# A change to a kernel

A Trainium2 kernel in raw Bass. Each change is traced through the code before it is run; then its result is given, and at the end why.

## The inputs

From the reference program:

~~~python
kernel_name = 'mk_flamingo_gated_d2_seqx_r8_0cca89'
~~~

The reference program's inputs, by name, type and shape:

~~~text
x: float32 [2, 512, 128]
ctx_1024: float32 [2, 32, 128]
mask_Bx1xSxS2_bk1: bool [2, 1, 512, 32]
g_xattn: float32 [2]
g_ffn: float32 [2]
L0_xattn_Wq: float32 [128, 128]
L0_xattn_bq: float32 [128]
L0_xattn_Wk: float32 [128, 128]
L0_xattn_bk: float32 [128]
L0_xattn_Wv: float32 [128, 128]
L0_xattn_bv: float32 [128]
L0_xattn_Wo: float32 [128, 128]
L0_xattn_bo: float32 [128]
L0_ffn_gamma1: float32 [128]
L0_ffn_Wq: float32 [128, 128]
L0_ffn_bq: float32 [128]
L0_ffn_Wdown: float32 [128, 64]
L0_ffn_bdown: float32 [64]
L0_ffn_Wup: float32 [64, 256]
L0_ffn_bup: float32 [256]
L0_ffn_Wo: float32 [128, 128]
L0_ffn_bo: float32 [128]
L0_ffn_gamma2: float32 [128]
L0_ffn_Wg: float32 [128, 8]
L0_ffn_bg: float32 [8]
L0_ffn_We: float32 [8, 128, 128]
L1_xattn_Wq: float32 [128, 128]
L1_xattn_bq: float32 [128]
L1_xattn_Wk: float32 [128, 128]
L1_xattn_bk: float32 [128]
L1_xattn_Wv: float32 [128, 128]
L1_xattn_bv: float32 [128]
L1_xattn_Wo: float32 [128, 128]
L1_xattn_bo: float32 [128]
L1_ffn_Wr: float32 [128, 64]
L1_ffn_br: float32 [64]
L1_ffn_Wup: float32 [64, 128, 32]
L1_ffn_bup: float32 [64, 32]
L1_ffn_Wgate: float32 [64, 128, 32]
L1_ffn_bgate: float32 [64, 32]
L1_ffn_Wdown: float32 [64, 32, 128]
L1_ffn_bdown: float32 [64, 128]
~~~

## The kernel

This version passes the check below. Parts that the changes do not touch are left out, as marked.

~~~python
from contextlib import ExitStack
import concourse.bass as bass
from concourse import mybir
ALU = mybir.AluOpType
ACT = mybir.ActivationFunctionType
AX = mybir.AxisListType
F32 = mybir.dt.float32
F32R = mybir.dt.float32r
U8 = mybir.dt.uint8
def at_least(eng, sem, value):
    if value > 0:
        eng.wait_ge(sem, value)
# ... lines 13 to 21 left out
def gated_layers(nc, a, out):
# ... lines 23 to 26 left out
    T = B * S
    P = 128
    NT = T // P
    TB = S // P
    L = a["L0_ffn_Wdown"].shape[1]
    E0 = a["L0_ffn_We"].shape[0]
    E1, _, EH = a["L1_ffn_Wup"].shape
    G = 64
    NG = T // G
    BUDGET = NG * 16
    NC = E1 * EH // P
    EC = P // EH
# ... lines 39 to 41 left out
    SC = float(HD) ** -0.5
    HALF = T // 2
    GH = HALF // G
    assert P == D and B == 2 and HALF == S == 512 and 2 * E1 == P and H * C == 512
    with ExitStack() as ctx:
# ... lines 47 to 52 left out
        def before(name, shape, dt=F32):
# ... lines 54 to 60 left out
        brow = sb("brow", [P, 8 * D + E0 + E1])
# ... lines 62 to 70 left out
        we = sb("we", [P, E0, D])
        wr = sb("wr", [P, E1])
        w_up_gate = sb("w_up_gate", [P, 2, E1, EH])
        wup, wgate = w_up_gate[:, 0], w_up_gate[:, 1]
        wdn = sb("wdn", [P, NC, D])
        bdn = sb("bdn", [P, 2, D])
        bug_in = sb("bug_in", [2 * NC, P])
        bug = sb("bug", [P, 2, NC])
# ... lines 79 to 88 left out
        less = sb("less", [P, HALF])
# ... lines 90 to 93 left out
        sel = sb("sel", [P, NC, P], F32R)
        halfcol = sb("halfcol", [P, 2])
        products = before("products", [P, 2, 2, H * H * HD])
        hg_high = sb("hg_high", [P, NC // 2, T])
        assert 2 * 2 * H * H * HD == NC // 2 * T
        hg_low = sb("hg_low", [P, NC // 2, T])
        early = hg_low[:, :, :].rearrange("p c t -> p (c t)")
        def hidden_values(c, b):
            return (hg_low, hg_high)[c // (NC // 2)][:, c % (NC // 2), b * HALF:(b + 1) * HALF]
        taken = [0]
        def shared(*dims):
# ... lines 105 to 109 left out
            assert taken[0] <= NC // 2 * T
# ... lines 111 to 114 left out
        wT = [sb(f"wT{l}", [P, 4, D]) for l in (0, 1)]
# ... lines 116 to 133 left out
        yT = sb("yT", [P, 3, 2, P])
# ... lines 135 to 142 left out
        oT = sb("oT", [P, 3, 2, D])
# ... lines 144 to 146 left out
        eB = sb("eB", [P, 2, H * H])
        xp = sb("xp", [P, 2, D])
        sq = sb("sq", [P, D])
        ssq = sb("ssq", [P, NT])
        lns = sb("lns", [P, NT])
        rms = sb("rms", [P, NT])
        h2 = sb("h2", [P, 2, D])
        h2T = sb("h2T", [P, P])
        gmx = sb("gmx", [P, NT])
        gex = sb("gex", [P, 2, E0])
        gsum = sb("gsum", [P, NT])
        grec = sb("grec", [P, NT])
        rmx = sb("rmx", [P, NT])
        rex = sb("rex", [P, 2, E1])
        rsum = sb("rsum", [P, NT])
        rrec = sb("rrec", [P, NT])
        rsc = sb("rsc", [P, TB, 2, E1])
        rT = sb("rT", [P, HALF])
        sorts = sb("sorts", [P, 2, HALF])
        sort = [sorts[:, i, :] for i in (0, 1)]
        gs = sb("gs", [P, GH])
        gmin = sb("gmin", [P, GH])
        allgs = sb("allgs", [P, 2 * HALF])
        small = sb("small", [P, 16, GH])
        tied = sb("tied", [P, 2, GH], mybir.dt.bfloat16)
        st2 = sb("st2", [P, 8])
        gt = sb("gt", [P, HALF])
        other = gt
        cum = sb("cum", [P, HALF])
        eq = sb("eq", [P, HALF])
        fs = sb("fs", [P, HALF])
        silu = sb("silu", [P, 4, HALF])
        e = (e0, silu[:, 0:2, :])
# ... lines 180 to 185 stand in the diff
        fsr = sb("fsr", [P, 2, HALF], F32R)
        hgate = allgs[:, :].rearrange("p (e d) -> p e d", e=E0)
        hgateT = gsb[:, 0:2, :].rearrange("p a t -> p (a t)")
        rden = sb("rden", [P, 2, TB])
        scale3 = sb("scale3", [P, 2, TB])
        fT = sb("fT", [P, T])
        diag = fT[:, :].rearrange("p (c q) -> p c q", c=GH)
        res = allgs[:, :].rearrange("p (t d) -> p t d", t=NT)
        pTA, pTB, pS0, pS1, pE0, pE1, pO, pW = [bank(n) for n in ("pTA", "pTB", "pS0", "pS1", "pE0", "pE1", "pO", "pW")]
        pS, pE = (pS0, pS1), (pE0, pE1)
        BC = (pS0, pS1, pTA, pTB)
        score_ps = pE1[:, 0:H * H]
        oraw = pE1[:, 2 * P:3 * P]
        xp_ps = pE1[:, 3 * P:4 * P]
        ld_x = [sem("ld_x0"), sem("ld_x1")]
        ld_ctx = sem("ld_ctx")
        ld_w = [[sem(f"ld_w{l}k"), sem(f"ld_w{l}qvo")] for l in (0, 1)]
        ld_gate = sem("ld_gate")
        ld_b = [sem("ld_b0"), sem("ld_b1")]
        ld_rows = [sem(f"ld_rows{k}") for k in range(3)]
        ld_mask = sem("ld_mask")
        ld_ffn0 = sem("ld_ffn0")
        ld_ffn1 = sem("ld_ffn1")
        ld_up = sem("ld_up")
        ld_bug = sem("ld_bug")
        stored = sem("stored")
        rows_zero = sem("rows_zero")
        eps_set = sem("eps_set")
        bdn_zero = sem("bdn_zero")
        consts = sem("consts")
        sel_done = sem("sel_done")
        pool_steps = sem("pool_steps")
        vec_steps = sem("vec_steps")
# ... lines 219 to 259 left out
        late_up_ps = sem("late_up_ps")
        late_gate_ps = sem("late_gate_ps")
        late_silu_done = sem("late_silu_done")
        late_gate_done = sem("late_gate_done")
# ... lines 264 to 275 left out
        allgs_done = sem("allgs_done")
# ... lines 277 to 313 left out
                CS7 CP4 CV6 DL3 CP5 DN4 CV7 CP6 DN5 DL4 CP7 DN6 DL5 DW3 DN7 DW4 DL6 DW5 DL7 DW6 DW7
            """,
            "gpsimd": """
                KB0 SC0 BN0 BN1 BQ0 BN2 BQ1 BA0 BA1 BN3 BQ2 BN4 BQ3 BA2 BN5 BA3 BQ4 CN0 BQ5 BA4 BN6 CN1 BA5 BQ6 BN7 CN2 BQ7
                BA6 CN3 BA7 CN4 CN5 CN6 CN7
            """,
        }
        ORDER = {engine: [word.partition("+") for word in words.split()] for engine, words in ORDER.items()}
        SPARE = {(word[:2], int(word[2:])): int(n) for word, _, n in ORDER["tensor"] if n}
        ORDER = {engine: [(word[:2], int(word[2:])) for word, _, _ in words] for engine, words in ORDER.items()}
        IN_BANK = {"TA": "AY AQ BY CY CQ DY", "TB": "SU AO BO BT CO", "S": "AS BK CS DL",
                   "E": "AT BX BZ CT", "O": "AV BM CV", "W": "SV AP BP BL CP"}
        place, use, uses = {}, {}, {}
        for group, steps_in in IN_BANK.items():
            names = ("S0", "S1") if group == "S" else (group,)
            for k, step in enumerate(s for s in ORDER["tensor"] if s[0] in steps_in.split()):
                place[step], use[step] = names[k % len(names)], k // len(names)
                uses[place[step]] = use[step] + 1
        filled = {name: sem(f"filled_{name}") for name in uses}
        emptied = {name: sem(f"emptied_{name}") for name in uses}
        score_bank = {"S0": pS0, "S1": pS1}
        bank_of = dict(score_bank, TA=pTA, TB=pTB, E=pE0, O=pO, W=pW)
        spare_values = ones[:, 0:256].bitcast(mybir.dt.bfloat16)
        def bank_free(pe, step, t):
            at_least(pe, emptied[place[step, t]], use[step, t])
        def in_bank(eng, step, t):
            if t >= 0:
                eng.wait_ge(filled[place[step, t]], use[step, t] + 1)
        def read_out(eng, step, t):
            eng.wait_ge(emptied[place[step, t]], use[step, t] + 1)
        LAST = 4
        def down_bank(b, j):
            if b == 0 or j < 2:
# ... lines 347 to 361 stand in the diff
        SCORE_PARTS = ((pTB, slice(0, 3 * P)), (pTA, slice(3 * P, TB * P)))
        SORT = []
        k = 2
        while k <= HALF:
            SORT.append((k, None))
            j = k // 4
            while j >= 1:
                SORT.append((k, j))
                j //= 2
            k *= 2
        MERGE = [(HALF, HALF // 2), (HALF, HALF // 4), (HALF, HALF // 8)]
        assert MERGE[-1][1] == G
        block = ctx.enter_context(nc.Block())
        @block.sync
        def _(sp):
            def col(name):
                return a[name].rearrange("(n a) -> n a", a=1)
            def row(name):
                return a[name].rearrange("(a n) -> a n", a=1)
            def attention_weight(l, i):
                sp.dma_start(w_in[l][:, i, :], a[f"L{l}_xattn_" + ("Wq", "Wk", "Wv", "Wo")[i]]).then_inc(
                    ld_w[l][int(i != 1)], 16)
            xr = a["x"].rearrange("b (t p) d -> p (b t) d", p=P)
            sp.dma_start(ctx_in[:, :], a["ctx_1024"].rearrange("b s d -> (b s) d")).then_inc(ld_ctx, 16)
            for i in (1, 0):
                attention_weight(0, i)
            sp.dma_start(x[:, 0:TB, :], xr[:, 0:TB, :]).then_inc(ld_x[0], 16)
            attention_weight(0, 2)
            attention_weight(0, 3)
            sp.dma_start(x[:, TB:NT, :], xr[:, TB:NT, :]).then_inc(ld_x[1], 16)
            for i in (1, 2, 0, 3):
                attention_weight(1, i)
            sp.dma_start(bcol[:, 2:3], col("L1_xattn_bq")).then_inc(ld_b[1], 16)
            sp.dma_start(bcol[:, 3:4], col("L1_xattn_bk")).then_inc(ld_b[1], 16)
            sp.wait_ge(rows_zero, 1)
            sp.dma_start(brow[0:1, BV1:BV1 + D], row("L1_xattn_bv")).then_inc(ld_rows[1], 16)
# ... lines 398 to 406 left out
            sp.dma_start(we[:, :, :], a["L0_ffn_We"].rearrange("e d f -> d e f")).then_inc(ld_ffn0, 16)
            for i, w in enumerate(("bup", "bgate")):
                sp.dma_start(bug_in[i * NC:(i + 1) * NC, :],
                             a["L1_ffn_" + w].rearrange("(c j) h -> c (j h)", j=EC)).then_inc(ld_bug, 16)
            for name, at, n in (("L0_ffn_bq", BQKV, D), ("L0_ffn_bo", BOF, D), ("L0_ffn_bg", BG, E0),
                                ("L1_xattn_bo", BO1, D), ("L1_ffn_br", BR, E1)):
                sp.dma_start(brow[0:1, at:at + n], row(name)).then_inc(ld_rows[2], 16)
# ... lines 414 to 416 left out
            sp.dma_start(wup[:, :, :], a["L1_ffn_Wup"].rearrange("e d h -> d e h")).then_inc(ld_up, 16)
            sp.dma_start(wgate[:, :, :], a["L1_ffn_Wgate"].rearrange("e d h -> d e h")).then_inc(ld_up, 16)
            sp.dma_start(wdn[:, :, :], a["L1_ffn_Wdown"].rearrange("(c j) h d -> (j h) c d", j=EC)).then_inc(ld_up, 16)
            sp.wait_ge(bdn_zero, 2)
            for b in range(2):
                sp.dma_start(bdn[b * E1:(b + 1) * E1, b, :], a["L1_ffn_bdown"]).then_inc(ld_up, 16)
# ... lines 423 to 428 left out
        def _(pool):
# ... lines 430 to 454 left out
            mask_from(swap[:, :], 0.0, (ALU.not_equal, 1.0, E1, [[-1, P]], 1), (ALU.not_equal, 1.0, -E1, [[-1, P]], 1))
            mask_from(samehalf[:, :].rearrange("p (b e) -> p b e", b=2), 1.0,
                      (ALU.is_ge, 0.0, 0, [[-E1, 2], [0, E1]], 1), (ALU.is_ge, 0.0, E1 - 1, [[E1, 2], [0, E1]], -1))
            mask_from(low2high[:, :].rearrange("p (b e) -> p b e", b=2), 1.0,
                      (ALU.is_ge, 0.0, E1 - 1, [[0, 2], [0, E1]], -1), (ALU.is_ge, 0.0, -1, [[1, 2], [0, E1]], 0))
# ... lines 460 to 464 left out
            mask_from(pair[:, :], 0.0, (ALU.not_equal, -0.5, 0, [[-1, P]], 1), (ALU.not_equal, -0.5, E1, [[-1, P]], 1),
                      (ALU.not_equal, -0.5, -E1, [[-1, P]], 1))
            mask_from(pair_eq[:, :], 0.0, (ALU.not_equal, -0.5, 0, [[-1, P]], 1), (ALU.not_equal, 0.5, E1, [[-1, P]], 1),
                      (ALU.not_equal, -0.5, -E1, [[-1, P]], 1))
            nc.gpsimd.memset(one_bf[:, :], 1.0)
            mask_from(halfcol[:, :], 1.0, (ALU.is_ge, 0.0, 0, [[-E1, 2]], 1), (ALU.is_ge, 0.0, E1 - 1, [[E1, 2]], -1))
            def scale_weights(_):
# ... lines 472 to 474 left out
                we2 = we[:, :, :].rearrange("p e f -> p (e f)")
# ... lines 476 to 508 left out
            for part in range(2):
                steps.wait()
                ins = nc.gpsimd.affine_select(out=spread_of, in_=spread_of.bitcast(F32), compare_op=ALU.not_equal, fill=1.0,
                                              base=-E1 * part, pattern=[[-EC, NC], [-1, EC], [0, EH]], channel_multiplier=1)
# ... lines 513 to 519 left out
        def _(act):
# ... lines 521 to 523 left out
            for i, g in enumerate(("g_xattn", "g_ffn")):
# ... lines 525 to 529 left out
            for name, at in (("L0_xattn_bv", BV0), ("L0_xattn_bo", BO0)):
                act.dma_start(brow[0:1, at:at + D], a[name].rearrange("(a n) -> a n", a=1)).then_inc(ld_rows[0], 16)
# ... lines 532 to 534 left out
            def setup0():
                act.wait_ge(setup_ps, 3)
                nc.scalar.activation(wT[0][:, 0, :], pE[0][:, 0:D], ACT.Copy).then_inc(wT_done, 1)
                nc.scalar.activation(wT[0][:, 2:4, :].rearrange("p i n -> p (i n)"), pE[0][:, D:3 * D],
# ... lines 539 to 542 left out
            def weights_ready(k):
                in_bank(act, "SU", k)
                if k == 0:
                    nc.scalar.activation(wT[1][:, 0:3, :].rearrange("p i n -> p (i n)"), pTB[:, P:P + 3 * D],
                                         ACT.Copy).then_inc(emptied["TB"], 1)
                elif k == 1:
                    steps.mark(nc.scalar.activation(wT[1][:, 3, :], pTB[:, P:2 * P], ACT.Copy))
                    act.wait_ge(ld_b[1], 32)
                    steps.mark(nc.scalar.mul(bqs[:, 1:2], bcol[:, 2:3], SC))
                    nc.scalar.activation(bug[:, :, :].rearrange("p i c -> p (i c)"), pTB[:, 2 * P:2 * P + 2 * NC],
                                         ACT.Copy).then_inc(emptied["TB"], 1)
                elif k == 2:
                    nc.scalar.activation(kT[1][:, :], pTB[:, P:P + B * C], ACT.Identity, bias=bcol[:, 3:4]).then_inc(kT_done[1], 1)
                    nc.scalar.activation(wdT[:, :], pTB[0:L, 2 * P:2 * P + D], ACT.Copy).then_inc(emptied["TB"], 1)
                elif k == 4:
                    kv = pTB[:, P:P + 2 * D].rearrange("p (g k d) -> p k g d", g=H, k=2)
# ... lines 559 to 562 left out
            def rstd_of(stage, t):
                n = stage * NT + t
                act.wait_ge(stats[stage], t + 1)
                logs = steps.mark(nc.scalar.activation(lnv[:, n:n + 1], mv[:, n, 1:2], ACT.Ln, bias=eps[:, 0:1]))
                steps.wait(logs)
                nc.scalar.activation(rstd[:, n:n + 1], lnv[:, n:n + 1], ACT.Exp, scale=-0.5).then_inc(rstd_done[stage], 1)
            def scales_b(t):
                n = NT + t
                act.wait_ge(stats[1], t + 1)
                log_u = steps.mark(nc.scalar.activation(lnu[:, t:t + 1], mv[:, n, 1:2], ACT.Ln, bias=eps[:, 1:2], scale=1.0 + 1e-6))
                log_v = steps.mark(nc.scalar.activation(lnv[:, n:n + 1], mv[:, n, 1:2], ACT.Ln, bias=eps[:, 0:1]))
# ... lines 574 to 578 left out
                nc.scalar.activation(ratio[:, t:t + 1], lnu[:, t:t + 1], ACT.Exp, bias=half_ln[:, t:t + 1],
                                     scale=0.5).then_inc(ratio_done, 1)
            def copy_yT(stage, t):
# ... lines 582 to 585 left out
                else:
                    in_bank(act, ("AQ", "BK", "CQ")[stage], t - 2)
                    dst = yT[:, stage, t % 2, :]
                nc.scalar.activation(dst, pTA[:, 0:P], ACT.Copy).then_inc(emptied["TA"], 1)
            def copy_q(l, t):
                in_bank(act, ("AQ", "CQ")[l], t)
                in_bank(act, ("AS", "CS")[l], t - 2)
                nc.scalar.activation(qT[:, l, t % 2, :], pTA[:, 256:256 + P], ACT.Identity,
                                     bias=bqs[:, l:l + 1], scale=SC).then_inc(emptied["TA"], 1)
# ... lines 595 to 601 left out
            def copy_oT(stage, t):
                in_bank(act, "ABC"[stage] + "O", t)
                in_bank(act, "ABC"[stage] + "P", t - 2)
                nc.scalar.activation(oT[:, stage, t % 2, :], pTB[:, 0:P], ACT.Copy).then_inc(emptied["TB"], 1)
# ... lines 606 to 615 left out
            def normalise_h2(t):
# ... lines 617 to 619 left out
                steps.mark(nc.scalar.activation(lns[:, t:t + 1], ssq[:, t:t + 1], ACT.Ln, bias=eps[:, 2:3], scale=1.0 / D))
# ... lines 621 to 625 left out
            def copy_h2T(t):
                in_bank(act, "BT", t)
                in_bank(act, "BL", t - 1)
                nc.scalar.activation(h2T[:, :], pTB[:, P:2 * P], ACT.Copy).then_inc(emptied["TB"], 1)
            def gate_exponentials(t):
                act.wait_ge(gmx_done, t + 1)
                nc.scalar.activation(gex[:, t % 2, :], pW[:, 256:256 + E0], ACT.Exp, bias=gmx[:, t:t + 1],
# ... lines 633 to 637 left out
                    ins = nc.scalar.activation(hgate[:, k, :], h2[:, t % 2, :], ACT.Copy, scale=gex[:, t % 2, k:k + 1])
                ins.then_inc(hgate_done[half], 1)
            def copy_hgT(half, t):
                in_bank(act, ("BX", "BZ")[half], t)
                in_bank(act, "BM", t - 1)
                nc.scalar.activation(hgateT[:, half * 512:(half + 1) * 512], pE0[:, :], ACT.Copy).then_inc(emptied["E"], 1)
            def router_exponentials(t):
                act.wait_ge(rmx_done, t + 1)
                at_least(act, rsc_done, t - 1)
                nc.scalar.activation(rex[:, t % 2, :], score_bank[place["DL", t]][:, 0:E1], ACT.Exp, bias=rmx[:, t:t + 1],
                                     accum_out=rsum[:, t:t + 1]).then_inc(emptied[place["DL", t]], 1)
            def rest_of_rstd(_):
                for t in range(TB, NT):
                    rstd_of(0, t)
            act.wait_ge(eps_set, 3)
            rstd_of(0, 0)
            setup0()
            for t in range(1, TB):
                rstd_of(0, t)
            for step, t in ORDER["scalar"]:
                {"XR": rest_of_rstd, "SU": weights_ready,
                 "AY": lambda t: copy_yT(0, t), "AQ": lambda t: copy_q(0, t), "AS": lambda t: exponentials(0, t),
                 "AT": lambda t: copy_eT(0, t), "AO": lambda t: copy_oT(0, t), "AP": scales_b,
                 "BY": lambda t: copy_yT(1, t), "BK": copy_qkv, "BR": head_exponentials, "BO": lambda t: copy_oT(1, t),
                 "BH": normalise_h2, "BT": copy_h2T, "BL": gate_exponentials,
                 "BF": lambda t: gate_inputs(0, t), "BG": lambda t: gate_inputs(1, t),
                 "BX": lambda t: copy_hgT(0, t), "BZ": lambda t: copy_hgT(1, t), "BM": lambda t: rstd_of(2, t),
                 "CY": lambda t: copy_yT(2, t), "CQ": lambda t: copy_q(1, t), "CS": lambda t: exponentials(1, t),
                 "CT": lambda t: copy_eT(1, t), "CO": lambda t: copy_oT(2, t), "CP": lambda t: rstd_of(3, t),
                 "DY": lambda t: copy_yT(3, t), "DL": router_exponentials}[step](t)
            for part, (bank, of) in enumerate(SCORE_PARTS):
                act.wait_ge(rT_ps, part + 1)
                nc.scalar.activation(rT[:, of], bank[:, of], ACT.Copy).then_inc(rT_done, 1)
# ... lines 671 to 679 stand in the diff
                at_least(act, hg_done, u - 3)
                nc.scalar.activation(silu[:, u % 4, :], pS[u % 2][:, :], ACT.Silu, bias=bug[:, 0, c:c + 1]).then_inc(silu_done, 1)
                if u == 2:
                    for bank, of in SCORE_PARTS:
# ... lines 684 to 690 stand in the diff
                nc.scalar.activation(allgs[:, at:at + n], bank[:, 0:n], ACT.Copy).then_inc(allgs_done, 1)
            act.wait_ge(allgs_done, 3)
            for i in range(BY_ACT):
                c = GH - BY_ACT + i
                steps.mark(nc.scalar.activation(larger_act[i], allgs[:, HALF:], ACT.Sign, bias=gs[:, c:c + 1], scale=-1.0))
                if i > 0:
                    steps.wait(steps.n - 1)
# ... lines 698 to 706 stand in the diff
        @block.tensor
        def _(pe):
            mm = nc.tensor.matmul
            transpose = nc.tensor.transpose
            def bias(dst, row):
                mm(dst, row0[:, :], row, start=True, stop=False)
            def values(l, b, dst):
                at = (BV0, BV1)[l]
                bias(dst, brow[:, at:at + D])
                return mm(dst, ctx4[:, b, :, :].rearrange("p j k -> p (j k)"), wT[l][:, 2, :], start=False, stop=True)
            pe.wait_ge(consts, 1)
            pe.wait_ge(ld_ctx, 16)
            transpose(pO[:, 0:B * C], ctx_in[:, :], ident[0:B * C, 0:B * C]).then_inc(setup_ps, 1)
            pe.wait_ge(ld_w[0][0], 16)
            transpose(pE1[:, 0:D], w_in[0][:, 1, :], ident[:, :]).then_inc(setup_ps, 1)
            pe.wait_ge(ctx_done, 2)
            pe.wait_ge(wk_done, 1)
            pe.wait_ge(ld_w[0][1], 48)
            for k, i in enumerate((0, 2, 3)):
                m = transpose(pE0[:, k * D:(k + 1) * D], w_in[0][:, i, :], ident[:, :])
            m.then_inc(setup_ps, 1)
            mm(pTA[:, 0:B * C], wT[0][:, 1, :], ctxT[:, :]).then_inc(setup_ps, 1)
            def keep_busy(step, t):
                if (step, t) in SPARE:
                    bank_free(pe, step, t)
                    for _ in range(SPARE[step, t]):
                        mm(bank_of[place[step, t]][:, :], spare_values[:, 0:P], spare_values)
            def values0(_):
                pe.wait_ge(ld_rows[0], 32)
                pe.wait_ge(consts, 2)
                pe.wait_ge(wT_done, 2)
                values(0, 0, pW[:, 0:D])
                values(0, 1, pW[:, D:2 * D]).then_inc(filled["W"], 1)
            def weights_ready(k):
                bank_free(pe, "SU", k)
                if k == 0:
                    pe.wait_ge(ld_w[1][0], 16)
                    pe.wait_ge(ld_w[1][1], 48)
                    for i in range(3):
                        m = transpose(pTB[:, P + i * D:P + (i + 1) * D], w_in[1][:, i, :], ident[:, :])
                elif k == 1:
                    pe.wait_ge(ld_bug, 32)
                    transpose(pTB[:, P:2 * P], w_in[1][:, 3, :], ident[:, :])
                    m = transpose(pTB[:, 2 * P:2 * P + 2 * NC], bug_in[:, :], ident[0:2 * NC, 0:2 * NC])
                elif k == 2:
                    read_out(pe, "SU", 0)
                    pe.wait_ge(ld_ffn0, 16 * 10)
                    mm(pTB[:, P:P + B * C], wT[1][:, 1, :], ctxT[:, :])
                    m = transpose(pTB[0:L, 2 * P:2 * P + D], fdown_in[:, :], ident[:, :])
                elif k == 3:
                    read_out(pe, "SU", 0)
                    pe.wait_ge(ld_rows[1], 16)
                    values(1, 0, pTB[:, P:P + D])
                    m = values(1, 1, pTB[:, P + D:P + 2 * D])
                elif k == 4:
                    read_out(pe, "SU", 2)
                    m = mm(pTB[:, P:P + 2 * D], wdT[:, :], fup_in[:, :])
                elif k == 5:
                    pe.wait_ge(ld_ffn0, 16 * 10)
                    m = mm(pTB[0:1, P:P + 2 * D], bdown_col[:, :], fup_in[:, :])
                m.then_inc(filled["TB"], 1)
            def transpose_y(stage, t):
# ... lines 769 to 773 left out
                transpose(pTA[:, 0:P], src, ident[:, :]).then_inc(filled["TA"], 1)
            def queries(l, t):
# ... lines 776 to 784 left out
                mm(pTA[:, 256:256 + P], wT[l][:, 0, :], yT[:, 2 * l, t % 2, :]).then_inc(filled["TA"], 1)
# ... lines 786 to 800 left out
            def attend(l, t):
# ... lines 802 to 807 left out
                for c in range(HC):
                    m = mm(pO[:, c * w9:(c + 1) * w9], eT[l][:, t % 2, c * P:(c + 1) * P],
                           vblk[l][:, b, c, :, :].rearrange("p j d -> p (j d)"))
                m.then_inc(filled["O"], 1)
            def transpose_o(stage, t):
# ... lines 813 to 817 left out
                transpose(pTB[:, 0:P], o[:, stage, t % 2, :], ident[:, :]).then_inc(filled["TB"], 1)
            def project_o(stage, t):
# ... lines 820 to 824 left out
                w = (wT[0][:, 3, :], fo[:, :], wT[1][:, 3, :])[stage]
                bias(pW[:, 0:D], brow[:, at:at + D])
                read_out(pe, step + "O", t)
                mm(pW[:, 0:D], oT[:, stage, t % 2, :], w, start=False, stop=True).then_inc(filled["W"], 1)
            def heads_qkv(t):
# ... lines 830 to 834 left out
                bias(bank[:, 0:3 * D], brow[:, BQKV:BQKV + 3 * D])
# ... lines 836 to 839 left out
                mm(bank[:, 0:3 * D], yT[:, 1, t % 2, :], wqkv[:, :], start=False, stop=True).then_inc(filled[place["BK", t]], 1)
            def transpose_h2(t):
                pe.wait_ge(h2_done, t + 1)
                bank_free(pe, "BT", t)
                transpose(pTB[:, P:2 * P], h2[:, t % 2, :], ident[:, :]).then_inc(filled["TB"], 1)
            def gate_logits(t):
                bank_free(pe, "BL", t)
                bias(pW[:, 256:256 + E0], brow[:, BG:BG + E0])
                read_out(pe, "BT", t)
                mm(pW[:, 256:256 + E0], h2T[:, :], wg[:, :], start=False, stop=True).then_inc(filled["W"], 1)
# ... lines 850 to 855 left out
            def experts(t):
                bank_free(pe, "BM", t)
                read_out(pe, "BX", t)
                read_out(pe, "BZ", t)
                for k in range(E0):
                    m = mm(pO[:, P:2 * P], hgateT[:, k * P:(k + 1) * P], we[:, k, :], start=k == 0, stop=k == E0 - 1)
                m.then_inc(filled["O"], 1)
            def router(t):
                bank = score_bank[place["DL", t]]
                bank_free(pe, "DL", t)
                bias(bank[:, 0:E1], brow[:, BR:BR + E1])
                read_out(pe, "DY", t)
                if t == 0:
                    pe.wait_ge(ld_ffn1, 16)
                mm(bank[:, 0:E1], yTD[:, t * P:(t + 1) * P], wr[:, :], start=False, stop=True).then_inc(filled[place["DL", t]], 1)
            for step, t in ORDER["tensor"]:
                keep_busy(step, t)
                {"SV": values0, "SU": weights_ready,
                 "AY": lambda t: transpose_y(0, t), "AQ": lambda t: queries(0, t), "AS": lambda t: scores(0, t),
                 "AT": lambda t: transpose_e(0, t), "AV": lambda t: attend(0, t), "AO": lambda t: transpose_o(0, t),
                 "AP": lambda t: project_o(0, t),
                 "BY": lambda t: transpose_y(1, t), "BK": heads_qkv, "BO": lambda t: transpose_o(1, t),
                 "BP": lambda t: project_o(1, t), "BT": transpose_h2, "BL": gate_logits,
                 "BX": lambda t: transpose_gated(0, t), "BZ": lambda t: transpose_gated(1, t), "BM": experts,
                 "CY": lambda t: transpose_y(2, t), "CQ": lambda t: queries(1, t), "CS": lambda t: scores(1, t),
                 "CT": lambda t: transpose_e(1, t), "CV": lambda t: attend(1, t), "CO": lambda t: transpose_o(2, t),
                 "CP": lambda t: project_o(2, t),
                 "DY": lambda t: transpose_y(3, t), "DL": router}[step](t)
            def transpose_scores(part, tiles):
                bank, of = SCORE_PARTS[part]
                pe.wait_ge(emptied[("TB", "TA")[part]], uses[("TB", "TA")[part]])
                pe.wait_ge(rsc_done, TB + of.stop // P)
                for j in tiles:
                    m = transpose(bank[:, j * P:(j + 1) * P], rsc[:, j, :, :].rearrange("p b e -> p (b e)"), ident[:, :])
                m.then_inc(rT_ps, 1)
# ... lines 891 to 905 stand in the diff
            transpose_scores(0, range(0, 3))
            transpose_scores(1, range(3, TB))
            for name, count in uses.items():
                pe.wait_ge(emptied[name], count)
            pe.wait_ge(oB_done, NT)
            pe.wait_ge(xp_copied, NT)
            pe.wait_ge(xp_done, NT)
            for u, (c, b) in enumerate(UNITS):
                at_least(pe, silu_done, u - 1)
                hidden_product(pS[u % 2][:, :], c, 0, b).then_inc(up_ps, 1)
                if u == 0:
                    continue
                at_least(pe, hg_done, u - 1)
# ... lines 919 to 925 stand in the diff
                    mm(pS[0][:, 0:columns], spare_values[:, 0:P], spare_values[:, 0:columns])
            pe.wait_ge(silu_done, len(UNITS))
# ... lines 928 to 942 stand in the diff
                else:
                    pe.wait_ge(compared_act, by_act + 1)
                    flags = larger_act[by_act]
# ... lines 946 to 954 stand in the diff
            keep_warm(2)
            pe.wait_ge(pick_vec, 2)
            tie, incl = tied[:, 0, :], tied[:, 1, :]
            mm(pW[:, 0:GH], upto[:, :], tie, start=True, stop=False)
            mm(pW[:, 0:GH], samehalf[:, :], incl, start=False, stop=False)
            mm(pW[:, 0:GH], low2high[:, :], incl[:, GH - 1:GH].to_broadcast([P, GH]), start=False, stop=True).then_inc(pick_ps, 1)
            keep_warm(4)
            pe.wait_ge(pick_vec, 3)
            mm(pO[:, 256:258], swap[:, :], st2[:, 2:4]).then_inc(pick_ps, 1)
            keep_warm(6)
            pe.wait_ge(pick_vec, 5)
# ... lines 966 to 976 stand in the diff
                if c == 0:
                    pe.wait_ge(fs_done, 2 * (b + 1))
                mm(BC[u % 4][:, :], sel[:, c, :], fsr[:, b, :]).then_inc(bc_ps, 1)
            for u in range(4):
                spread(u)
            for u, (c, b) in enumerate(TAIL):
                if u + 4 < len(TAIL):
                    spread(u + 4)
                if u == 5:
                    pe.wait_ge(fs_whole, 1)
                    for j in range(TB):
                        m = mm(pO[:, 2 * j:2 * j + 2], fs[:, j * P:(j + 1) * P], halfcol[:, :])
                    m.then_inc(den_ps, 1)
                if u >= len(TAIL) - LAST:
                    continue
                pe.wait_ge(h_done, u + 1)
                for j in range(TB):
                    tokens = slice(j * P, (j + 1) * P)
                    if c == NC - 1:
                        mm(down_bank(b, j), fs[:, tokens], bdn[:, b, :], start=False, stop=False)
                    m = mm(down_bank(b, j), hidden_values(c, b)[:, tokens], wdn[:, c, :],
                           start=c == 0 and (j == 0 or b == 1 and j >= 2), stop=c == NC - 1 and j == TB - 1)
                m.then_inc(down_used, 1)
            for j in range(TB):
                tokens = slice(j * P, (j + 1) * P)
                mm(down_bank(1, j), fs[:, tokens], bdn[:, 1, :], start=False, stop=False)
                for c in range(NC - LAST, NC):
                    if j == 0:
                        pe.wait_ge(h_done, NC + c + 1)
                    m = mm(down_bank(1, j), hidden_values(c, 1)[:, tokens], wdn[:, c, :], start=False,
                           stop=c == NC - 1 and j >= 1)
                m.then_inc(tile_done, 1)
        @block.vector
        def _(dve):
            v = nc.vector
            steps = Steps(dve, vec_steps)
            v.memset(brow[:, :], 0.0).then_inc(rows_zero, 1)
            for k, val in enumerate((1e-5, 1e-11, 1e-6)):
                v.memset(eps[:, k:k + 1], val).then_inc(eps_set, 1)
            v.memset(bdn[E1:P, 0, :], 0.0).then_inc(bdn_zero, 1)
            v.memset(bdn[0:E1, 1, :], 0.0).then_inc(bdn_zero, 1)
# ... lines 1018 to 1023 left out
            def setup0():
                dve.wait_ge(setup_ps, 1)
                v.tensor_copy(ctxT[:, :], pO[:, 0:B * C]).then_inc(ctx_done, 1)
                v.tensor_copy(ctx4[:, :, :, :], pO[:, 0:B * C].rearrange("p (b k) -> p b k", b=B).unsqueeze(2)
                              .to_broadcast([P, B, CH, C])).then_inc(ctx_done, 1)
                dve.wait_ge(setup_ps, 2)
                v.tensor_copy(wT[0][:, 1, :], pE[1][:, 0:D]).then_inc(wk_done, 1)
            def weights_ready(k):
                in_bank(dve, "SU", k)
                if k == 3:
                    for b in range(B):
                        masked_values(1, b, pTB[:, P + b * D:P + (b + 1) * D])
                    dve.wait_ge(vblk_done, 4)
                    v.memset(scale3[:, 0, 0:1], 0.0).then_inc(emptied["TB"], 1)
                elif k == 5:
                    kvp = pTB[0:1, P:P + 2 * D].rearrange("p (g k d) -> p k g d", g=H, k=2)
                    kvb = bup_row[:, :].rearrange("p (g k d) -> p k g d", g=H, k=2)
                    dve.wait_ge(ld_ffn0, 16 * 10)
                    steps.mark(v.tensor_tensor(brow[0:1, BQKV + D:BQKV + 2 * D].rearrange("p (g d) -> p g d", g=H),
                                               kvp[:, 0], kvb[:, 0], ALU.add))
                    steps.wait()
                    v.tensor_tensor(brow[0:1, BQKV + 2 * D:BQKV + 3 * D].rearrange("p (d g) -> p g d", g=H),
                                    kvp[:, 1], kvb[:, 1], ALU.add).then_inc(emptied["TB"], 1)
            def values0(_):
                dve.wait_ge(consts, 2)
                in_bank(dve, "SV", 0)
                for b in range(B):
                    masked_values(0, b, pW[:, b * D:(b + 1) * D])
# ... lines 1052 to 1054 left out
            def statistics(stage, *tiles):
# ... lines 1056 to 1058 left out
                for k, t in enumerate(tiles):
# ... lines 1060 to 1092 left out
            def attended(l, t):
                s, stage = "AC"[l], 2 * l
                o9 = pO[:, 0:H * HC9].rearrange("p (h d) -> p h d", h=H)
# ... lines 1096 to 1107 left out
            def attention_added(l, t):
                s = "AC"[l]
                in_bank(dve, s + "P", t)
                v.scalar_tensor_tensor(out=x[:, t, :], in0=pW[:, 0:D], scalar=tg[:, l:l + 1], in1=x[:, t, :],
# ... lines 1112 to 1146 left out
            def heads_added(t):
# ... lines 1148 to 1152 left out
                v.scalar_tensor_tensor(out=xp_ps, in0=yAB[:, t, :], scalar=ratio[:, t:t + 1], in1=pW[:, 0:D],
# ... lines 1154 to 1159 left out
            def gate_maximum(t):
                in_bank(dve, "BL", t)
                v.tensor_reduce(gmx[:, t:t + 1], pW[:, 256:256 + E0], AX.X, ALU.max, negate=True).then_inc(gmx_done, 1)
            def experts_added(t):
# ... lines 1164 to 1168 left out
                v.scalar_tensor_tensor(out=x[:, t, :], in0=pO[:, P:2 * P], scalar=grec[:, t:t + 1], in1=x[:, t, :],
# ... lines 1170 to 1172 left out
            def router_maximum(t):
                in_bank(dve, "DL", t)
                v.tensor_reduce(rmx[:, t:t + 1], score_bank[place["DL", t]][:, 0:E1], AX.X, ALU.max,
# ... lines 1176 to 1187 left out
            v.tensor_scalar(kT[0][:, :], pTA[:, 0:B * C], bcol[:, 1:2], None, ALU.add).then_inc(kT_done[0], 1)
# ... lines 1189 to 1215 left out
            def hidden_units(first, last):
                for u in range(first, last):
# ... lines 1218 to 1220 left out
                    v.scalar_tensor_tensor(out=hidden_values(c, b), in0=pE[u % 2][:, :], scalar=bug[:, 1, c:c + 1],
# ... lines 1222 to 1233 left out
            lo, hi = slice(0, E1), slice(E1, P)
# ... lines 1235 to 1258 left out
            for f in range(2 * GH - BY_ACT):
                b, c = divmod(f, GH)
                dve.wait_ge(allgs_done, b + 2)
                at_least(dve, counted, f - FLAGS + 1)
                v.tensor_scalar(larger[:, f % FLAGS, :], allgs[:, b * HALF:(b + 1) * HALF], gs[:, c:c + 1], None,
                                ALU.is_lt).then_inc(compared, 1)
            dve.wait_ge(counted, 2 * GH)
            steps.mark(v.tensor_copy(count, pE0[:, 0:GH]))
# ... lines 1267 to 1276 left out
            steps.mark(v.tensor_reduce(st2[:, 1:2], pO[:, 0:P], AX.X, ALU.max))
# ... lines 1278 to 1280 left out
            v.tensor_tensor_scan(incl, ones[:, 0:GH], tie, 0.0, ALU.mult, ALU.add).then_inc(pick_vec, 1)
            dve.wait_ge(pick_ps, 2)
            steps.mark(v.scalar_tensor_tensor(out=key, in0=pW[:, 0:GH], scalar=-1.0, in1=tie, op0=ALU.add, op1=ALU.mult))
# ... lines 1284 to 1293 left out
            v.tensor_tensor(thr, pO[:, 256:257], st2[:, 2:3], ALU.min).then_inc(pick_vec, 1)
            dve.wait_ge(pick_vec, 4)
            v.tensor_scalar(eq[:, :], rT[:, :], thr, None, ALU.is_equal, ALU.add, accum_out=st2[:, 5:6]).then_inc(pick_vec, 1)
            steps.mark(v.tensor_scalar(room, pO[:, 257:258], st2[:, 3:4], -float(G), ALU.add, ALU.mult))
            dve.wait_ge(pick_vec, 5)
            steps.wait()
            steps.mark(v.tensor_tensor_scan(cum[:, :], ones[:, :], eq[:, :], -float(NG * G) + HALF, ALU.mult, ALU.add))
            dve.wait_ge(pick_ps, 4)
            steps.mark(v.tensor_tensor(need, room, pW[:, 0:1], ALU.subtract))
            steps.wait()
            steps.mark(v.scalar_tensor_tensor(out=eq[:, :], in0=cum[:, :], scalar=need, in1=eq[:, :],
                                              op0=ALU.is_le, op1=ALU.mult))
            steps.wait()
            dve.wait_ge(compared_thr, 1)
            v.scalar_tensor_tensor(out=gt[:, :], in0=less[:, :], scalar=-1.0, in1=eq[:, :], op0=ALU.mult,
                                   op1=ALU.max).then_inc(mask_done, 1)
            dve.wait_ge(mask_done, 1)
            dve.wait_ge(rT_low, 1)
            def chosen_scores(b):
                of = slice(b * E1, (b + 1) * E1)
                for part in range(2):
                    v.tensor_tensor(fsr[part * E1:(part + 1) * E1, b, :], gt[of, :],
                                    split_scores[of, part, :].bitcast(F32), ALU.mult).then_inc(fs_done, 1)
            chosen_scores(0)
            dve.wait_ge(hg_done, len(UNITS))
            def results(b):
                if b == 0:
                    dve.wait_ge(down_used, NC)
                for j in range(TB):
                    t = b * TB + j
                    if b == 1:
                        dve.wait_ge(tile_done, max(2, j + 1))
                    v.scalar_tensor_tensor(out=res[:, t, :], in0=down_bank(b, j),
                                           scalar=rden[:, b, j:j + 1], in1=x[:, t, :],
                                           op0=ALU.mult, op1=ALU.add).then_inc(res_done, 1)
            late_product = {}
            for u, (c, b) in enumerate(TAIL):
                if (c, b) in LATE:
                    steps.wait(late_product[c, b])
                dve.wait_ge(bc_ps, u + 1)
                part = hidden_values(c, b)
# ... lines 1335 to 1342 stand in the diff
                    late_product[LATE[i]] = steps.mark(v.tensor_tensor(part, late_silu[i], part, ALU.mult))
                if u == 9:
                    dve.wait_ge(den_ps, 1)
                    steps.mark(v.tensor_scalar(rden[:, :, :], pO[:, 0:2 * TB].rearrange("p (j b) -> p b j", b=2),
                                               1e-6, None, ALU.add))
                    steps.wait()
                    steps.mark(v.reciprocal(scale3[:, :, :], rden[:, :, :]))
                    steps.wait()
                    steps.mark(v.tensor_scalar(rden[:, :, :], scale3[:, :, :], tg[:, 3:4], None, ALU.mult))
                    steps.wait()
                if u == NC + 6:
                    results(0)
            results(1)
def kernel(**inputs):
    import numpy as _np
    import concourse.bacc as _bacc
    from concourse import mybir as _mybir
    from concourse.bass_utils import run_bass_kernel_spmd as _run
    nc = _bacc.Bacc("TRN2", target_bir_lowering=False, num_devices=1)
    arrays, args = {}, {}
    for name, value in inputs.items():
        arr = _np.ascontiguousarray(value)
        arrays[f"in_{name}"] = arr
        args[name] = nc.dram_tensor(f"in_{name}", arr.shape, _mybir.dt.from_np(arr.dtype), kind="ExternalInput").ap()
    out = nc.dram_tensor("out_0", inputs["x"].shape, _mybir.dt.float32, kind="ExternalOutput").ap()
    gated_layers(nc, args, out)
    r = _run(nc, [arrays], core_ids=[0])
    return r.results[0]["out_0"]
~~~

## The check

Each version is built for the chip and then run in the instruction-level simulator with its race detector on. The run must end, and the outputs must be finite and agree with the reference within bounds. A version can fail by a data race, a semaphore race, a deadlock, NaN or inf, wrong values, a read of memory that it has not written, or a refusal by the build. The simulator fills memory that was never written with NaN and refuses most reads of bytes that still belong to an earlier tile. The race detector takes semaphore waits and drains, with what follows from them, as order. Queue order serves between TensorE's matmuls and transposes, except in the row-tile case below; on another engine it does not order a compute instruction's write after an earlier compute instruction's read, whatever the distance. It also counts as data races, when nothing orders them, two engines on one PSUM bank and 32-partition quadrant, reads included; two matmuls from different row tiles of one tiling mode into one bank and quadrant; and two Pool instructions in which different Q7 cores both read or both write the same 16 partitions, the cores being counted from each operand's start partition. A wait on an engine's compute instruction covers its earlier compute instructions. Most reads of SBUF or PSUM bytes last written under another tensor's name are refused, padding included.

## Change 1, to the kernel above

~~~diff
--- before.py
+++ after.py
@@ -180,6 +180,10 @@
         eT = (eT0, silu[:, 2:4, :])
         gsb = sb("gsb", [P, 3, HALF])
         FLAGS, BY_ACT = 6, 3
+        BY_VECTOR = 2 * GH - BY_ACT
+        FLAG_ORDER = list(range(BY_VECTOR))
+        for i in range(BY_ACT):
+            FLAG_ORDER.insert(len(FLAG_ORDER) - BY_ACT + i, BY_VECTOR + i)
         larger = gsb[:, :, :].rearrange("p a t -> p (a t)").bitcast(mybir.dt.bfloat16).rearrange("p (k t) -> p k t", k=FLAGS)
         larger_act = [t.bitcast(mybir.dt.bfloat16) for t in (less[:, 0:HALF // 2], less[:, HALF // 2:], eq[:, HALF // 2:])]
         split_scores = sb("split_scores", [P, 2, HALF], F32R)
@@ -347,15 +351,15 @@
                 return pE[b][:, j * P:(j + 1) * P]
             return (pW, pO)[j - 2][:, P:2 * P]
         TAIL = [(c, b) for b in range(2) for c in range(NC)]
-        LATE = [(c, 1) for c in range(NC - 8, NC)]
+        LATE = [(c, 1) for c in range(NC - 11, NC)]
         UNITS = [(c, b) for c in range(NC) for b in range(2) if (c, b) not in LATE]
-        LATE_INSIDE = 6
-        late_silu = [wide[:, k, :] for wide in (we[:, :, :].rearrange("p (k e) d -> p k (e d)", k=2),
-                                                wup[:, 0:E1 // 2, :].rearrange("p (k e) h -> p k (e h)", k=2),
-                                                wgate[:, 0:E1 // 2, :].rearrange("p (k e) h -> p k (e h)", k=2))
-                     for k in range(2)]
-        late_silu[2:2] = [w[:, :, :].rearrange("p i n -> p (i n)") for w in wT]
-        LATE_BANKS = ((pO, pW), (pTA, pTB))
+        LATE_INSIDE, LATE_SORT = 5, 8
+        late_silu = [we[:, k * TB:(k + 1) * TB, :].rearrange("p e d -> p (e d)") for k in range(2)]
+        late_silu += [w[:, :, :].rearrange("p i n -> p (i n)") for w in wT]
+        late_silu += [brow[:, k * HALF:(k + 1) * HALF] for k in range(2)]
+        late_silu += [t[:, 0:2, :, :].rearrange("p a b n -> p (a b n)") for t in (yT, o, oT)]
+        late_silu += [w[:, 0:HALF // EH, :].rearrange("p e h -> p (e h)") for w in (wup, wgate)]
+        LATE_BANKS = ((pO, pW), (pTA, pTB)) * 4 + ((pS1, pE1), (pTA, pTB), (pS1, pE1))
         def late_with(u):
             i = u * LATE_INSIDE // len(UNITS)
             return i if (u + 1) * LATE_INSIDE // len(UNITS) > i else None
@@ -671,9 +675,9 @@
             def late_unit(i):
                 c, b = LATE[i]
                 act.wait_ge(late_up_ps, i + 1)
-                nc.scalar.activation(late_silu[i], LATE_BANKS[i % 2][0][:, :], ACT.Silu, bias=bug[:, 0, c:c + 1]).then_inc(late_silu_done, 1)
+                nc.scalar.activation(late_silu[i], LATE_BANKS[i][0][:, :], ACT.Silu, bias=bug[:, 0, c:c + 1]).then_inc(late_silu_done, 1)
                 act.wait_ge(late_gate_ps, i + 1)
-                nc.scalar.activation(hidden_values(c, b), LATE_BANKS[i % 2][1][:, :], ACT.Identity,
+                nc.scalar.activation(hidden_values(c, b), LATE_BANKS[i][1][:, :], ACT.Identity,
                                      bias=bug[:, 1, c:c + 1]).then_inc(late_gate_done, 1)
             for u, (c, b) in enumerate(UNITS):
                 act.wait_ge(up_ps, u + 1)
@@ -684,7 +688,7 @@
                         nc.scalar.activation(split_scores[:, 0, of], bank[:, of], ACT.Copy).then_inc(rT_high, 1)
                 if late_with(u) is not None:
                     late_unit(late_with(u))
-            for i in range(LATE_INSIDE, len(LATE)):
+            for i in range(LATE_INSIDE, LATE_SORT):
                 late_unit(i)
             for part, (bank, at, n) in enumerate(((pTA, 0, 256), (pW, 256, 256), (pTB, 512, 512))):
                 act.wait_ge(allgs_ps, part + 1)
@@ -698,9 +702,12 @@
                     nc.scalar.activation(larger_act[i - 1], larger_act[i - 1], ACT.Relu).then_inc(compared_act, 1)
             steps.wait()
             nc.scalar.activation(larger_act[BY_ACT - 1], larger_act[BY_ACT - 1], ACT.Relu).then_inc(compared_act, 1)
+            late_unit(8)
+            late_unit(9)
             act.wait_ge(pick_vec, 4)
             nc.scalar.activation(less[:, :], rT[:, :], ACT.Sign, bias=st2[:, 6:7], scale=-1.0,
                                  accum_out=st2[:, 4:5]).then_inc(compared_thr, 1)
+            late_unit(10)
             orr = out.rearrange("b (t p) d -> p (b t) d", p=P)
             act.wait_ge(res_done, 7)
             act.dma_start(orr[:, 6:7, :], res[:, 6:7, :]).then_inc(stored, 16)
@@ -891,15 +898,22 @@
             def hidden_product(dst, c, which, b):
                 weights = (wup, wgate)[which][:, c * EC:(c + 1) * EC, :].rearrange("p j h -> p (j h)")
                 return mm(dst, weights, yTD[:, b * HALF:(b + 1) * HALF])
-            def late_unit(i):
+            def late_up(i):
                 c, b = LATE[i]
                 at_least(pe, late_silu_done, i - 1)
                 if i == 1:
                     pe.wait_ge(rT_done, 2)
                     pe.wait_ge(rT_high, 2)
-                hidden_product(LATE_BANKS[i % 2][0][:, :], c, 0, b).then_inc(late_up_ps, 1)
+                if i == 9:
+                    pe.wait_ge(allgs_done, 3)
+                hidden_product(LATE_BANKS[i][0][:, :], c, 0, b).then_inc(late_up_ps, 1)
+            def late_gate(i):
+                c, b = LATE[i]
                 at_least(pe, late_gate_done, i - 1)
-                hidden_product(LATE_BANKS[i % 2][1][:, :], c, 1, b).then_inc(late_gate_ps, 1)
+                hidden_product(LATE_BANKS[i][1][:, :], c, 1, b).then_inc(late_gate_ps, 1)
+            def late_unit(i):
+                late_up(i)
+                late_gate(i)
             pe.wait_ge(ld_up, 16 * 5)
             pe.wait_ge(emptied["E"], uses["E"])
             hidden_product(pE[0][:, :], *UNITS[0][:1], 1, UNITS[0][1]).then_inc(gate_ps, 1)
@@ -919,7 +933,7 @@
                 hidden_product(pE[u % 2][:, :], c, 1, b).then_inc(gate_ps, 1)
                 if late_with(u) is not None:
                     late_unit(late_with(u))
-            for i in range(LATE_INSIDE, len(LATE)):
+            for i in range(LATE_INSIDE, LATE_SORT):
                 late_unit(i)
             def keep_warm(n, columns=HALF):
                 for _ in range(n):
@@ -928,15 +942,15 @@
             keep_warm(4)
             pe.wait_ge(rT_done, 2)
             pe.wait_ge(rT_high, 2)
-            pe.wait_ge(late_silu_done, len(LATE))
-            pe.wait_ge(late_gate_done, len(LATE))
+            pe.wait_ge(late_silu_done, LATE_SORT)
+            pe.wait_ge(late_gate_done, LATE_SORT)
             dg = diag.rearrange("p c q -> p (c q)")
             for part, (bank, at, n) in enumerate(((pTA, 0, 256), (pW, 256, 256), (pTB, 512, 512))):
                 pe.wait_ge(diag_done, part + 1)
                 mm(bank[:, 0:n], ones[:, 0:P], dg[:, at:at + n]).then_inc(allgs_ps, 1)
             pe.wait_ge(hg_done, len(UNITS))
-            for f in range(2 * GH):
-                by_act = f - (2 * GH - BY_ACT)
+            for n, f in enumerate(FLAG_ORDER):
+                by_act = f - BY_VECTOR
                 if by_act < 0:
                     pe.wait_ge(compared, f + 1)
                     flags = larger[:, f % FLAGS, :]
@@ -946,9 +960,12 @@
                 for k in range(TB):
                     c = f // GH * TB + k
                     m = mm(pE0[:, c:c + 1], flags[:, k * P:(k + 1) * P], one_bf[:, :],
-                           start=f == 0 and k == 0, stop=f == 2 * GH - 1 and k == TB - 1)
+                           start=n == 0 and k == 0, stop=n == 2 * GH - 1 and k == TB - 1)
                 m.then_inc(counted, 1)
-                keep_warm(1, 3 * P)
+                if f in (3, 6, 9, 12):
+                    (late_up, late_gate)[f // 3 % 2 == 0](8 + (f - 3) // 6)
+                elif f < 3 or f > 12:
+                    keep_warm(1, 3 * P)
             keep_warm(2)
             pe.wait_ge(pick_vec, 1)
             mm(pO[:, 0:P], ones[:, 0:P], eq[:, 0:P]).then_inc(pick_ps, 1)
@@ -966,11 +983,14 @@
             pe.wait_ge(compared_thr, 1)
             mm(pW[:, 0:1], pair[:, :], st2[:, 4:5], start=True, stop=False)
             mm(pW[:, 0:1], pair_eq[:, :], st2[:, 5:6], start=False, stop=True).then_inc(pick_ps, 1)
-            keep_warm(15)
+            late_unit(10)
+            keep_warm(6)
             pe.wait_ge(silu_done, len(UNITS))
             pe.wait_ge(hg_done, len(UNITS))
             pe.wait_ge(sel_done, 1)
             pe.wait_ge(allgs_done, 3)
+            pe.wait_ge(late_silu_done, len(LATE))
+            pe.wait_ge(late_gate_done, len(LATE))
             def spread(u):
                 c, b = TAIL[u]
                 at_least(pe, h_done, u - 3)
@@ -1335,8 +1355,8 @@
                 v.tensor_tensor(part, BC[u % 4][:, :], part, ALU.mult).then_inc(h_done, 1)
                 if u == 4:
                     chosen_scores(1)
-                if 10 <= u < 10 + 2 * len(LATE) and u % 2 == 0:
-                    i = (u - 10) // 2
+                if 3 <= u < 3 + 2 * len(LATE) and u % 2 == 1:
+                    i = (u - 3) // 2
                     if i == 0:
                         dve.wait_ge(late_gate_done, len(LATE))
                     part = hidden_values(*LATE[i])
~~~

### Trace

1. The diff, hunk by hunk.
 - Setup adds `BY_VECTOR`, and `FLAG_ORDER` places the three ACT flags among the DVE flags.
 - `LATE` grows from 8 to 11 units and `UNITS` shrinks. `LATE_INSIDE, LATE_SORT = 5, 8`. `late_silu` gets new homes in we, wT, brow, yT, o, oT, wup and wgate. `LATE_BANKS` becomes an 11-entry list.
 - ACT: banks are indexed by `[i]`, the tail loop stops at `LATE_SORT`, units 8 and 9 follow the Relus, and unit 10 follows the thr Sign.
 - PE: the late unit splits into `late_up` and `late_gate`, and `i == 9` waits `allgs_done`. The waits before allgs drop to `LATE_SORT`. The flag loop is reordered with late matmuls inside. Unit 10 goes after the pair matmuls, and full waits come before `spread`.
 - DVE: late products run at odd u from 3.

2. Sizes. `H * C == 512`, `2 * E1 == P` and the products assert (4·H·128 = NC/2·1024) give NC = H. `c in range(NC - 11, NC)` with NC = 16 gives EH = 32, EC = 4. E0 = 8 follows if hgate covers 1024 columns as eight rows of 128. T = 1024 and GH = 8. LATE is (5,1)..(15,1), 11 units, and UNITS has 10 + 11 = 21.

3. `late_with(u)` with 5 and 21: u=4: 20//21=0, 25//21=1, unit 0. u=8 gives 1, u=12 gives 2, u=16 gives 3, and u=20 (100//21=4, 105//21=5) gives 4. Five units are inside, then `range(5, 8)`; ACT and PE use the same function. Unit 1 waits `rT_high` 2, which ACT raises at u == 2, before it reaches u=8. No cycle.

4. Are the eleven scratch views 512 wide? `we[:, k*4:(k+1)*4, :]` is 4·128. wT is 4·128. brow is 8·128+72 wide, and 0:512 and 512:1024 fit. `yT[:, 0:2, :, :]` is 2·2·128, and oT likewise. `wup[:, 0:16, :]` is 16·32. All are fp32 SBUF with ACT as writer, which is legal. The definition of `o` is left out, but `o[:, stage, t % 2, :]` feeds a 128-column transpose with three stages, so the same shape is implied.

5. Is any of these bytes still wanted when ACT overwrites it? brow: its readers are `bias(...)` matmuls, the last in `router`. `late_silu[4]` is written only after `act.wait_ge(late_up_ps, 5)`, on a matmul later in PE's in-order queue. yT, o and oT are read by PE steps before the units, and the same wait covers them. The DVE write of brow at k == 5 is followed by `emptied["TB"]`, on which PE waits. wup experts 0 to 15 belong to c = 0..3, all in UNITS. Unit 9 writes them after `late_up_ps` 10, and the remaining unit 10 uses c = 15, experts 60 to 63. For wgate the same: its write comes with unit 10, whose gate product reads experts 60 to 63, not 0 to 15. That is disjoint, even though ACT may write before late_gate(10) runs.

6. New destinations: units 0 to 2 write `hidden_values(5..7, 1)`, which lie in hg_low, the home of `early` and `shared` tensors. Formerly DVE wrote them inside UNITS. Could an early tensor be live? Unit 0 comes after PE's u=4, where PE had waited `emptied` of every bank, `oB_done`, `xp_done` and `hg_done` 3. These waits carry PE, ACT and DVE history, and DVE already writes hg_low at u=0. The list of shared tensors is left out, so a Pool reader cannot be ruled out by text, though no printed line keeps one alive this late.

7. Banks for units 0 to 7 alternate as before. Unit i waits `late_silu_done` i-1 and `late_gate_done` i-1, which frees the bank pair of i-2. PE then waits 8 and 8 before allgs writes pTA, pW and pTB.

8. FLAG_ORDER by hand: start 0..12. i=0 inserts 13 at 10. i=1, length 14, inserts 14 at 12. i=2, length 15, inserts 15 at 14. The result is 0..9, 13, 10, 14, 11, 15, 12. All 16 appear once, the first is 0 and the last is 12. `start=n == 0 and k == 0` clears pE0 once. Columns 4..7 take f=8..15 in any order, the first overwriting cleared bits. Stop falls on n = 15.

9. Does DVE's slot wait still mean what it did? `at_least(dve, counted, f - FLAGS + 1)` at f=12 asks for 7, and positions 0..6 are flags 0..6. Slot 0 held flag 6, so it is free. For f=6, counted 1 is flag 0. This holds because the order is identity up to 9. Final `counted` is 16.

10. Late matmuls in the loop: f=3, 1%2 = 1, picks `late_up(8)`. f=6 picks `late_gate(8)`. f=9 picks `late_up(9)`. f=12, 9//6 = 1, picks `late_gate(9)`. Each occurs once, in order. f = 13, 14, 15 fall to `keep_warm`, on pS0.
 pS1 and pE1 for unit 8: PE waited `silu_done` 21 and `hg_done` 21, so u=19's readers are finished. The count sits in pE0, another bank. Unit 9 takes pTA/pTB after `allgs_done` 3, with ACT's copies complete.

11. Deadlock between ACT and PE? Flag 13 at n=10 waits `compared_act` 1. ACT raises all three before `late_unit(8)`, whose up product was issued at f=3. ACT's unit 9 waits late_gate_ps 10, issued at n=15, where PE needs only DVE's flag 12. DVE needs counted 7. Then DVE reaches pick_vec 4 with PE's pick steps, none waiting for ACT's late work. ACT then does Sign and `compared_thr`. PE passes that and issues unit 10: `late_silu_done` 9 and `late_gate_done` 9 were met by unit 8. ACT runs `late_unit(10)` before waiting `res_done`. The chain ends.

12. WAR on `less`: Sign writes it after pick_vec 4, which comes after `counted` 16, so PE has read the flags.

13. Before `spread`, PE waits 11 and 11, which frees pS1, pTA and pTB for BC, and pE1 for `down_bank(1, j)`. pO and pW were last read by late work before step 7's waits.

14. DVE products: odd u 3..23 give i 0..10. LATE[i] is consumed at u = 21+i; 3+2i < 21+i for every i ≤ 10 (23 against 31), so the `late_product` key exists and `steps.wait` orders the two multiplies. At u=3 `late_gate_done` 11 is already guaranteed through PE's wait and `bc_ps`. `late_silu[i]` was written by an earlier ACT instruction, covered by that wait. u=9 carries product 3 and then the rden steps; `steps.wait()` only adds waiting.

15. Odd length 21: printed users take `u % 2`, `u % 4` and `len(UNITS)`. The calls to `hidden_units` are left out; the printed waits need all 21.

16. Weighing: no printed line gives a fault. The riskiest new access is ACT writing hg_low at unit 0, closed by `act.wait_ge(late_up_ps, i + 1)` behind PE's emptied and `hg_done` waits. The scratch in `wgate[:, 0:16]` is closed by disjoint experts. The unseen shared list and `hidden_units` calls leave some doubt. The forecast is that it will pass.

Verdict before the run: it passes the check (chance of passing: 83 in 100).

### Result

The version passed the check. It also gave the right result on a Trainium2 chip.

## Why change 1 passed

A near version deadlocked:

~~~text
DeadlockException: Deadlock detected!
simulate(): machine quiescent with 63 timeline(s) still parked — deadlock:
  core 0 I-1187: parked on SemWait { wait: SyncWait { sync_type: semaphore, id: 177, ant_name: Some("late_gate_ps"), wait_mode: sem_ge_imm, wait_value: Some(10), wait_reg: None }, receive_overhead_ns: 8 }
  core 0 I-2514: parked on SemWait { wait: SyncWait { sync_type: semaphore, id: 183, ant_name: Some("compared_act"), wait_mode: sem_ge_imm, wait_value: Some(1), wait_reg: None }, receive_overhead_ns: 29 }
[cut]
~~~

From that version to this one:

~~~diff
--- before.py
+++ after.py
@@ -695,6 +695,4 @@
                 nc.scalar.activation(allgs[:, at:at + n], bank[:, 0:n], ACT.Copy).then_inc(allgs_done, 1)
             act.wait_ge(allgs_done, 3)
-            late_unit(8)
-            late_unit(9)
             for i in range(BY_ACT):
                 c = GH - BY_ACT + i
@@ -705,4 +703,6 @@
             steps.wait()
             nc.scalar.activation(larger_act[BY_ACT - 1], larger_act[BY_ACT - 1], ACT.Relu).then_inc(compared_act, 1)
+            late_unit(8)
+            late_unit(9)
             act.wait_ge(pick_vec, 4)
             nc.scalar.activation(less[:, :], rT[:, :], ACT.Sign, bias=st2[:, 6:7], scale=-1.0,
~~~

The easiest place to break is the loop of waits between ScalarE and TensorE inside the flag loop. `FLAG_ORDER` runs 0 to 9, 13, 10, 14, 11, 15, 12. TensorE therefore meets `pe.wait_ge(compared_act, by_act + 1)` for flag 13 at n = 10. It issues `late_gate(9)` only after flag 12, at n = 15. ScalarE's unit 9 waits for that product through `act.wait_ge(late_gate_ps, i + 1)`, value 10.

In this version the Relus that raise `compared_act` to 3 stand before `late_unit(8)` and `late_unit(9)`, so TensorE passes flags 13, 14 and 15 without either of these two units being finished.

The near version had both calls before the flag comparisons. Unit 8 could finish, since its products follow flags 3 and 6. Unit 9 then held ScalarE at `late_gate_ps` 10 while TensorE stood at `compared_act` 1. The message prints exactly these two waits. It names no engines, so I-1187 as ScalarE's and I-2514 as TensorE's is likely.

The deciding rule comes from the code: each engine's block runs its waits in program order, so a wait must not precede the increment that its own supplier needs. The message confirms the cycle. Unit 10 avoids a similar one because ScalarE raises `compared_thr` before `late_unit(10)`.

The trace in hindsight. The forecast was right. Step 11 decided it: ACT "raises all three before `late_unit(8)`", while the gate product of unit 9 comes only at n = 15. Step 8's order and step 10's placing of the four products were recounted and hold. So were the late slots u = 4, 8, 12, 16, 20 and the final products at 23 against 31.



NC = 16 in step 2 was assumed, though the printed `NC = E1 * EH // P` and the shape of L1_ffn_Wup, [64, 128, 32], force it. Step 4 on the shape of `o`, step 6 on the tensors from `shared`, step 11 on the pick steps and step 15 on the calls to `hidden_units` rested partly on left-out lines. The pass settles these doubts for the checker, and the chip run gave the right result.

To carry over. When extra units are placed inside a loop where one engine consumes another's flags, list both engines' waits in program order. Check that the flag producer raises every flag before it waits for a product that the consumer issues after those flags.
